# A change to a kernel

A Trainium2 kernel in Tile. Each change is traced through the code before it is run; then its result is given, and at the end why.

## The inputs

From the reference program:

~~~python
kernel_name = 'mk_flamingo_gated_d2_seqx_r4_6a84ba'
~~~

The reference program's inputs, by name, type and shape:

~~~text
x: float32 [16, 128, 256]
ctx_1024: float32 [16, 128, 256]
mask_BxSxS2_ff1: float32 [16, 128, 128]
g_xattn: float32 [2]
g_ffn: float32 [2]
L0_xattn_igate_w: float32 [8, 768]
L0_xattn_igate_b: float32 [8]
L0_xattn_fgate_w: float32 [8, 768]
L0_xattn_fgate_b: float32 [8]
L0_xattn_ln_scale: float32 [256]
L0_ffn_router_w: float32 [8, 256]
L0_ffn_expert_bias: float32 [8]
L0_ffn_w1: float32 [8, 512, 256]
L0_ffn_w3: float32 [8, 512, 256]
L0_ffn_w2: float32 [8, 256, 512]
L0_ffn_sw1: float32 [2, 512, 256]
L0_ffn_sw3: float32 [2, 512, 256]
L0_ffn_sw2: float32 [2, 256, 512]
L1_xattn_Wq: float32 [256, 256]
L1_xattn_bq: float32 [256]
L1_xattn_Wk: float32 [256, 256]
L1_xattn_bk: float32 [256]
L1_xattn_Wv: float32 [256, 256]
L1_xattn_bv: float32 [256]
L1_ffn_router_w: float32 [16, 256]
L1_ffn_correction_bias: float32 [16]
L1_ffn_gate_w: float32 [16, 256, 64]
L1_ffn_up_w: float32 [16, 256, 64]
L1_ffn_down_w: float32 [16, 64, 256]
L1_ffn_shared_gate_w: float32 [512, 256]
L1_ffn_shared_up_w: float32 [512, 256]
L1_ffn_shared_down_w: float32 [256, 512]
~~~

## The kernel

This version passes the check below. Parts that the changes do not touch are left out, as marked.

~~~python
import math
import numpy as _np
from contextlib import ExitStack
import concourse.bass as bass
import concourse.tile as tile
from concourse import mybir
from concourse.bass import ts
from concourse.masks import make_identity
from concourse._compat import with_exitstack
F32 = mybir.dt.float32
I32 = mybir.dt.int32
BF16 = mybir.dt.bfloat16
AF = mybir.ActivationFunctionType
ALU = mybir.AluOpType
AX = mybir.AxisListType
PSUM = bass.MemoryType.PSUM
P = 128
B = 16
S = 128
D = 256
KC = D // P
G = 4
GB = B // G
TG = GB * S
LN_EPS = 1e-5
# ... lines 26 to 28 left out
NSH = 2
# ... lines 30 to 33 left out
VW = 32
# ... lines 35 to 39 left out
NGRP = 4
EPG = E1 // NGRP
TOP1 = 4
NEG = -1.0e30
NT0 = (2 * B * S + E0 * (P - 1)) // P
NS0 = NT0 * P
WROW = KC * HID0
NHF = 2
BH = B // NHF
GW = EPG * H1
NT1 = (2 * BH * S + NGRP * (P - 1)) // P
NS1 = NT1 * P
XR = D + E1
@with_exitstack
def flamingo_kernel(ctx: ExitStack, tc: tile.TileContext, a: dict, out: bass.AP):
    nc = tc.nc
    sync = nc.sync
    cst = ctx.enter_context(tc.tile_pool(name="cst", bufs=1))
    res = ctx.enter_context(tc.tile_pool(name="res", bufs=1))
    ident = cst.tile([P, P], F32, name="ident")
    make_identity(nc, ident)
    mhalf = cst.tile([P, B], F32, name="mhalf")
    nc.gpsimd.memset(mhalf, -0.5)
    caus = cst.tile([P, P], F32, name="caus")
# ... lines 64 to 68 left out
    def head_mask(name, nh, dh, val):
        t = cst.tile([P, nh], F32, name=name)
        nc.gpsimd.memset(t, val)
        nc.gpsimd.affine_select(
            out=t, in_=t, compare_op=ALU.is_ge, fill=0.0, base=0,
            pattern=[[-dh, nh]], channel_multiplier=1,
        )
        nc.gpsimd.affine_select(
            out=t, in_=t, compare_op=ALU.is_ge, fill=0.0, base=dh - 1,
            pattern=[[dh, nh]], channel_multiplier=-1,
        )
        return t
    hm1 = head_mask("hm1", P // DH1, DH1, 1.0)
    hpar = cst.tile([P, 2], F32, name="hpar")
    nc.vector.tensor_reduce(hpar, hm1.rearrange("p (r j) -> p j r", j=2), AX.X, ALU.add)
    def rev_iota(name, n):
        t = cst.tile([P, n], F32, name=name)
        nc.gpsimd.iota(
            t, pattern=[[-1, n]], base=n, channel_multiplier=0,
            allow_small_or_imprecise_dtypes=True,
        )
        return t
    rev8 = rev_iota("rev8", E0)
    before = cst.tile([P, P], BF16, name="before")
# ... lines 93 to 97 left out
    onesb = cst.tile([P, P], BF16, name="onesb")
    nc.gpsimd.memset(onesb, 1.0)
    pcol = cst.tile([P, 1], F32, name="pcol")
    nc.gpsimd.iota(pcol, pattern=[[0, 1]], base=0, channel_multiplier=1, allow_small_or_imprecise_dtypes=True)
    segm = cst.tile([P, E0, B], F32, name="segm")
    nc.gpsimd.memset(segm, 1.0)
    nc.gpsimd.memset(segm[:, :, 0:1], 0.0)
    segm1 = cst.tile([P, NGRP, BH], F32, name="segm1")
    nc.gpsimd.memset(segm1, 1.0)
    nc.gpsimd.memset(segm1[:, :, 0:1], 0.0)
    tidx = cst.tile([P, P], F32, name="tidx")
# ... lines 109 to 111 left out
    iota16 = cst.tile([P, E1], F32, name="iota16")
# ... lines 113 to 115 left out
    lower = cst.tile([P, NGRP, NGRP], F32, name="lower")
# ... lines 117 to 121 left out
    x_g = [res.tile([P, GB, D], F32, name=f"x{g}") for g in range(G)]
    def new_xnT(g):
        return res.tile([P, KC, TG], F32, tag="xnT", name="xnT", bufs=4)
    def tok(ap, g):
        return ap[g * GB : (g + 1) * GB].rearrange("b s d -> s b d")
    def bc(ap, shape):
        return ap.unsqueeze(len(shape) - 1).to_broadcast(shape)
    def pick_first_max(pool, l3, n, rev, rows, key):
        m = pool.tile([P, rows], F32, tag=key + "m", name=key + "m")
        nc.vector.tensor_reduce(m, l3, AX.X, ALU.max)
        sc = pool.tile([P, rows, n], F32, tag=key + "s", name=key + "s")
# ... lines 133 to 136 left out
        r = pool.tile([P, rows], F32, tag=key + "r", name=key + "r")
        nc.vector.tensor_reduce(r, sc, AX.X, ALU.max)
        oh = pool.tile([P, rows, n], F32, tag=key + "o", name=key + "o")
        nc.vector.tensor_tensor(oh, sc, bc(r, [P, rows, n]), ALU.is_equal)
        return m, oh
    dr = ctx.enter_context(tc.tile_pool(name="dr", bufs=1, space=bass.MemoryType.DRAM))
    wp = ctx.enter_context(tc.tile_pool(name="w0", bufs=1))
    w0_stack = ExitStack()
    s2c = w0_stack.enter_context(tc.tile_pool(name="s2c", bufs=1))
    s2 = w0_stack.enter_context(tc.tile_pool(name="s2", bufs=2))
    s2p = w0_stack.enter_context(tc.tile_pool(name="s2p", bufs=1, space=PSUM))
    st1_stack = ExitStack()
    s1c = st1_stack.enter_context(tc.tile_pool(name="s1c", bufs=1))
    s1 = st1_stack.enter_context(tc.tile_pool(name="s1", bufs=2))
    ctxT_src = a["ctx_T"].rearrange("(c p) t -> p c t", p=P)
    cx_g = {}
    def load_x(g):
        sync.dma_start(out=x_g[g], in_=tok(a["x"], g))
    def load_c(g):
        t = s1.tile([P, KC, TG], F32, tag="ctxT", name="ctxT", bufs=3)
        sync.dma_start(out=t, in_=ctxT_src[:, :, ts(g, TG)])
        cx_g[g] = t
    load_x(0)
    wg = s1c.tile([P, 2, 3 * KC, 32], F32, name="wg")
    for j, n in enumerate("if"):
        sync.dma_start(out=wg[:, j], in_=a[f"L0_xattn_{n}gate_w_T"].rearrange("(c p) h -> p c h", p=P))
    gb = s1c.tile([P, 2], F32, name="gb")
# ... lines 164 to 166 left out
    gt = cst.tile([P, 4], F32, name="gt")
    sync.dma_start(out=gt[:, 0:2], in_=a["g_xattn"].partition_broadcast(P))
    sync.dma_start(out=gt[:, 2:4], in_=a["g_ffn"].partition_broadcast(P))
    bk = s1c.tile([P, KC], F32, name="bk")
    sync.dma_start(out=bk, in_=a["L1_xattn_bk"].rearrange("(c p) -> p c", p=P))
    wk = s1c.tile([P, KC, D], F32, name="wk")
    sync.dma_start(out=wk, in_=a["L1_xattn_Wk_T"].rearrange("(c p) o -> p c o", p=P))
    wv = s1c.tile([P, KC, D], F32, name="wv")
    sync.dma_start(out=wv, in_=a["L1_xattn_Wv_T"].rearrange("(c p) o -> p c o", p=P))
    bv = s1c.tile([P, D], F32, name="bv")
    sync.dma_start(out=bv, in_=a["L1_xattn_bv"].partition_broadcast(P))
    lsg = s1c.tile([P, D], F32, name="lsg")
    sync.dma_start(out=lsg, in_=a["L0_xattn_ln_scale"].partition_broadcast(P))
    cx_b = {}
    def load_v(b):
        cx = s1.tile([P, D], F32, tag="cx", name="cx", bufs=3)
        sync.dma_start(out=cx, in_=a["ctx_1024"][b])
        cx_b[b] = cx
# ... lines 185 to 188 left out
    rw0 = s2c.tile([P, KC, E0], F32, name="rw0")
    sync.dma_start(out=rw0, in_=a["L0_ffn_router_w_T"].rearrange("(c p) e -> p c e", p=P))
    rb0 = s2c.tile([P, E0], F32, name="rb0")
    sync.dma_start(out=rb0, in_=a["L0_ffn_expert_bias"].partition_broadcast(P))
    shw = []
    def load_shared(e):
        w13 = wp.tile([P, 2, KC, HID0], F32, tag=f"w13{e}", name="w13")
        for j in range(2):
            sync.dma_start(
                out=w13[:, j], in_=a[f"L0_ffn_sw{1 + 2 * j}_T"][e].rearrange("(c p) f -> p c f", p=P)
            )
        w2 = wp.tile([P, HC0, D], F32, tag=f"w2{e}", name="w2")
        sync.dma_start(out=w2, in_=a["L0_ffn_sw2_T"][e].rearrange("(c p) f -> p c f", p=P))
        shw.append((w13[:, 0], w13[:, 1], w2))
    bq = wp.tile([P, KC], F32, name="bq")
    sync.dma_start(out=bq, in_=a["L1_xattn_bq"].rearrange("(c p) -> p c", p=P))
    rw1 = wp.tile([P, KC, E1], F32, name="rw1")
    sync.dma_start(out=rw1, in_=a["L1_ffn_router_w_T"].rearrange("(c p) e -> p c e", p=P))
    rb1 = wp.tile([P, E1], F32, name="rb1")
    sync.dma_start(out=rb1, in_=a["L1_ffn_correction_bias"].partition_broadcast(P))
    m_d = [dr.tile([P, S], F32, name=f"m_d{g}") for g in range(G)]
    xn_d = dr.tile([B * S, D], F32, name="xn_d")
    kz_d = [dr.tile([P, KC, 2, TG], F32, name=f"kz_d{g}") for g in range(G)]
    va_d = [dr.tile([P, GB, NH1, VW], F32, name=f"va_d{g}") for g in range(G)]
    ys_d = dr.tile([NS0, D], F32, name="ys_d")
    xs1_d = [dr.tile([NS1, XR], F32, name=f"xs1_{h}") for h in range(NHF)]
    ys1_d = [dr.tile([NS1, D], F32, name=f"ys1_{h}") for h in range(NHF)]
    zero = cst.tile([P, XR], F32, name="zero")
    nc.gpsimd.memset(zero, 0.0)
    onesf = cst.tile([P, E0], F32, name="onesf")
# ... lines 219 to 222 left out
    tf1h = cst.tile([P, 1], F32, name="tf1h")
    nc.vector.tensor_scalar(tf1h, tf1, 0.5, None, ALU.mult)
    wgc = s1c.tile([P, 2, KC, 32], F32, name="wgc")
    nc.vector.tensor_tensor(wgc, wg[:, :, KC : 2 * KC, :], wg[:, :, 2 * KC : 3 * KC, :], ALU.add)
    vv_n = [s1c.tile([P, NH0, 2 * DH0], F32, name=f"vv{i}") for i in range(3)]
    vs_n = [s1c.tile([P, 2, NH1, VW], F32, name=f"vs{i}") for i in range(2)]
# ... lines 229 to 231 left out
    bkm = s1c.tile([P, KC, 2], F32, name="bkm")
# ... lines 233 to 240 left out
    def ln_stats(key, pool):
        g = key[1]
        mv = pool.tile([P, GB, 2], F32, name="ln_mv")
        rs = pool.tile([P, GB], F32, name="ln_rs")
        ln_g[key] = (mv, rs)
        for t in range(GB):
            st = pool.tile([P, 6], F32, name="ln_st1")
            nc.vector.bn_stats(st, x_g[g][:, t, :])
            nc.vector.bn_aggr(mv[:, t, :], st)
        nc.gpsimd.tensor_scalar(rs, mv[:, :, 1], LN_EPS, None, ALU.add)
        nc.gpsimd.tensor_tensor(rs, rs, mhalf[:, 0:GB], ALU.pow)
    def ln_apply(key, pr, xn):
        mv, rs = ln_g[key]
        for i in range(2):
            t = 2 * pr + i
            nc.vector.tensor_scalar(
                xn[:, i, :], x_g[key[1]][:, t, :], mv[:, t, 0:1], rs[:, t : t + 1], ALU.subtract, ALU.mult
            )
        ln_g[key, pr] = xn
    def ln_turn(key, pr, psum):
        if pr == 0:
            xnT_g[key] = new_xnT(key[1])
        xn = ln_g.pop((key, pr))
        tp = psum.tile([P, KC, 2, P], F32, tag="tp", name="ln_tp", bufs=2)
        for i in range(2):
            for c in range(KC):
                nc.tensor.transpose(tp[:, c, i, :], xn[:, i, ts(c, P)], ident)
        nc.scalar.copy(xnT_g[key][:, :, ts(pr, 2 * P)], tp.rearrange("p c i s -> p c (i s)"))
    def apply1(g, pr):
        ln_apply((1, g), pr, s1.tile([P, 2, D], F32, tag="xn", name="xn"))
    def apply2(g, pr):
        t = g * GB + 2 * pr
        xn = s2.tile([P, 2, D], F32, tag="xn2", name="xn2", bufs=3)
        ln_apply((2, g), pr, xn)
        sync.dma_start(out=xn_d.rearrange("(t p) d -> p t d", p=P)[:, t : t + 2, :], in_=xn)
    def gate_proj(g):
        ps = s2p.tile([P, 2, P], F32, tag="tp", name="gps", bufs=2)
        for j in range(2):
            for k in range(2 * KC):
                c = k % KC
                w_, src = (wg[:, j, c, :], xnT_g[1, g]) if k < KC else (wgc[:, j, c, :], cx_g[g])
                for i in range(GB):
                    nc.tensor.matmul(
                        ps[ts(i, 32), j, :], w_, src[:, c, ts(i, S)],
                        start=(k == 0), stop=(k == 2 * KC - 1), tile_position=(0, 32 * i),
                    )
        gate_g[g] = ps
    def gate_act(g):
        ps = gate_g[g]
        e = s1.tile([P, S], F32, name="ge")
        nc.scalar.activation(e, ps[:, 1, :], AF.Abs, bias=gb[:, 1:2])
        nc.scalar.activation(e, e, AF.Exp, scale=-1.0)
        nc.scalar.activation(e, e, AF.Ln, bias=1.0)
        mn = s1.tile([P, S], F32, name="gmn")
        nc.vector.tensor_scalar(mn, ps[:, 1, :], gb[:, 1:2], 0.0, ALU.add, ALU.min)
        gate_g[g] = (ps, e, mn)
    def gate_scan(g):
        ps, e, mn = gate_g[g]
        cs = s1.tile([P, S], F32, name="gcs")
        nc.vector.tensor_tensor_scan(cs, mn, e, 0.0, ALU.add, ALU.subtract)
        av = s1.tile([P, S], F32, name="gav")
        nc.vector.scalar_tensor_tensor(av, ps[:, 0, :], gb[:, 0:1], cs, ALU.add, ALU.subtract)
        mx = s1.tile([P, S], F32, name="gmx")
        nc.vector.tensor_tensor_scan(mx, av, av, -3.0e38, ALU.max, ALU.max)
        nc.vector.tensor_tensor(cs, cs, mx, ALU.add)
        nc.vector.tensor_scalar(mx, mx, -1.0, -0.5 * math.log(DH0), ALU.mult, ALU.add)
        sync.dma_start(out=m_d[g], in_=mx)
        gate_g[g] = (av, cs)
    def gate_turn(g):
        mt = s2p.tile([P, 2, P], F32, tag="tp", name="mt", bufs=2)
        for i, t in enumerate(gate_g[g]):
            nc.tensor.transpose(mt[:, i, :], t, ident)
        at_ = s1.tile([P, P], F32, name="gaT")
        nc.vector.tensor_copy(at_, mt[:, 0, :])
        en = s1.tile([P, GB, 32], F32, name="en")
        nc.scalar.activation(en.rearrange("p i r -> p (i r)"), mt[:, 1, :], AF.Exp, scale=-1.0)
        gate_g[g] = (at_, en)
    def k_proj(g, o):
        ps = s2p.tile([P, TG], F32, tag="e", name="kps", bufs=4)
        for c in range(KC):
            nc.tensor.matmul(
                ps, wk[:, c, ts(o, P)], cx_g[g][:, c, :], start=(c == 0), stop=(c == KC - 1)
            )
        kz = s1.tile([P, 2, TG], F32, tag="kst", name="kst")
        for j in range(2):
            nc.scalar.activation(
                kz[:, j, :], ps, AF.Identity, bias=bkm[:, o, j : j + 1], scale=hpar[:, j : j + 1]
            )
        sync.dma_start(out=kz_d[g][:, o], in_=kz)
    def v_proj(g, pr):
        ps = s2p.tile([P, 2, D], F32, tag="e", name="vps", bufs=4)
# ... lines 332 to 337 left out
        va = vs_n[pr]
# ... lines 339 to 343 left out
    def value_copy(b):
        nc.gpsimd.tensor_copy(
            vv_n[b % 3][:, :, 0:DH0], cx_b.pop(b).rearrange("p (h d) -> p h d", h=NH0)
        )
    dm_b = {}
    def mlstm_load(b):
        g, i = divmod(b, GB)
        t = s1.tile([P, NH0, S], F32, tag="dm", name="dm", bufs=3)
        sync.dma_start(out=t, in_=m_d[g][i * 32 : i * 32 + NH0, :].partition_broadcast(P))
        dm_b[b] = t
    def mlstm_decay(b, q):
        g, i = divmod(b, GB)
        t = dm_b[b]
        if q == 0:
            nc.vector.tensor_tensor(t, t, caus.unsqueeze(1).to_broadcast([P, NH0, S]), ALU.add)
        for h in (2 * q, 2 * q + 1, 2 * q + 4, 2 * q + 5):
            n = i * 32 + h
            nc.scalar.activation(t[:, h, :], t[:, h, :], AF.Exp, bias=gate_g[g][0][:, n : n + 1])
    def mlstm_scores(b, q):
        g, i = divmod(b, GB)
        if q == 0:
            hT_b[b] = s1.tile([P, 4, KC, S], F32, tag="ct", name="ct")
        ct, dm = hT_b[b], dm_b[b].rearrange("p (c r) s -> p r c s", r=4)
        qp = [s2p.tile([P, 4, S], F32, tag=f"qp{j}", name="qp")[:, 0:KC, :] for j in range(2)]
# ... lines 368 to 376 left out
    def mlstm_values(b):
        ct = hT_b.pop(b)
        vv = vv_n[b % 3]
        hp = s2p.tile([P, NH0 // 2, S], F32, tag="tp", name="hp", bufs=2)
# ... lines 381 to 386 left out
        hs = s1.tile([P, NH0 // 2, S], F32, tag="hs", name="hs")
        nc.scalar.copy(hs, hp)
        hT_b[b] = hs
    def mlstm_back(b):
        g, i = divmod(b, GB)
        hs = hT_b.pop(b)
        pb = s2p.tile([P, NH0, 2 * DH0], F32, tag="tp", name="pb", bufs=2)
# ... lines 394 to 396 left out
        nrm = s1.tile([P, NH0], F32, name="nrm")
# ... lines 398 to 401 left out
        h = s1.tile([P, NH0, DH0], F32, tag="h", name="h", bufs=3)
        nc.vector.tensor_tensor(h, pb[:, :, 0:DH0], bc(nrm, [P, NH0, DH0]), ALU.mult)
        h2 = h.rearrange("p h d -> p (h d)")
        st = s1.tile([P, 6], F32, name="hst")
        nc.vector.bn_stats(st, h2)
        mv = s1.tile([P, 2], F32, tag="hmv", name="hmv", bufs=3)
        nc.vector.bn_aggr(mv, st)
        rs = s1.tile([P, 1], F32, tag="hrs", name="hrs", bufs=3)
# ... lines 410 to 412 left out
    def mlstm_close(b):
        g, i = divmod(b, GB)
        h2, mv, rs = h_b.pop(b)
        nc.vector.scalar_tensor_tensor(h2, h2, mv[:, 0:1], lsg, ALU.subtract, ALU.mult)
        xt = x_g[g][:, i, :]
        nc.vector.scalar_tensor_tensor(xt, h2, rs, xt, ALU.mult, ALU.add)
    sh_g = {}
    def shared_gate(g, f):
        e, f_ = divmod(f, HC0)
        gp = s2p.tile([P, TG], F32, tag="e", name="gp", bufs=4)
        for c in range(KC):
            nc.tensor.matmul(
                gp, shw[e][0][:, c, ts(f_, P)], xnT_g[2, g][:, c, :], start=(c == 0), stop=(c == KC - 1)
            )
        sg = s2.tile([P, TG], F32, tag="sg", name="sg")
        nc.scalar.activation(sg, gp, AF.Silu)
        sh_g[g, f] = sg
    def shared_up(g, f):
        e, f_ = divmod(f, HC0)
        up = s2p.tile([P, TG], F32, tag="e", name="up", bufs=4)
        for c in range(KC):
            nc.tensor.matmul(
                up, shw[e][1][:, c, ts(f_, P)], xnT_g[2, g][:, c, :], start=(c == 0), stop=(c == KC - 1)
            )
        hT = s2.tile([P, TG], F32, tag="hT", name="hT", bufs=6)
        nc.vector.tensor_tensor(hT, up, sh_g[g, f], ALU.mult)
        sh_g[g, f] = hT
    def shared_down(g, e, t):
        yp = s2p.tile([P, D], F32, tag="e", name="yp", bufs=4)
        for f in range(HC0):
            nc.tensor.matmul(
                yp, sh_g[g, e * HC0 + f][:, ts(t, P)], shw[e][2][:, f, :], start=(f == 0), stop=(f == HC0 - 1)
            )
        xt = x_g[g][:, t, :]
        nc.vector.tensor_tensor(xt, yp, xt, ALU.add)
    def shared_scale(e):
        w2 = shw[e][2].rearrange("p f d -> p (f d)")
        nc.gpsimd.tensor_scalar(w2, w2, tf0, None, ALU.mult)
    lg = s2c.tile([P, B, E0], F32, name="lg0")
    def logits0(g):
        ps = s2p.tile([P, GB, E0], F32, tag="tp", name="r0ps", bufs=2)
        for i in range(GB):
            for c in range(KC):
                nc.tensor.matmul(
                    ps[:, i, :], xnT_g[2, g][:, c, ts(i, P)], rw0[:, c, :], start=(c == 0), stop=(c == KC - 1)
                )
        nc.vector.tensor_tensor(
            lg[:, ts(g, GB), :], ps, rb0.unsqueeze(1).to_broadcast([P, GB, E0]), ALU.add
        )
    si_j = [cst.tile([P, B], I32, name=f"si{j}") for j in range(2)]
    wt_j = [cst.tile([P, B], F32, name=f"wt{j}") for j in range(2)]
    ei = s2c.tile([P, NT0], I32, name="ei")
    ti = s2c.tile([P, NT0], I32, name="ti")
    def route0():
# ... lines 467 to 470 left out
        ohb = s2c.tile([P, B * E0], BF16, name="ohb")
# ... lines 472 to 475 left out
        pre = s2p.tile([P, B, E0], F32, tag="qp0", name="pre")
        nc.tensor.matmul(pre.rearrange("p t e -> p (t e)"), before, ohb, start=True, stop=True)
        tot = s2p.tile([P, B, E0], F32, tag="qp1", name="tot")
        nc.tensor.matmul(tot.rearrange("p t e -> p (t e)"), onesb, ohb, start=True, stop=True)
        yield
        tt = s2c.tile([P, E0, B], F32, name="tt")
        nc.vector.tensor_copy(tt, tot.rearrange("p t e -> p e t"))
        inc = s2c.tile([P, E0, B], F32, name="inc")
# ... lines 484 to 487 left out
        nt = s2c.tile([P, E0], I32, name="nt")
        nc.vector.tensor_scalar(nt, inc[:, :, B - 1], float(P - 1), None, ALU.add)
        nc.vector.tensor_scalar(nt, nt, 7, None, ALU.logical_shift_right)
        ntf = s2c.tile([P, E0], F32, name="ntf")
        nc.vector.tensor_copy(ntf, nt)
        end = s2c.tile([P, E0], F32, name="end")
# ... lines 494 to 500 left out
        slot = s2c.tile([P, B, E0], F32, name="slot")
        nc.vector.tensor_tensor(slot, pre, inc.rearrange("p e t -> p t e"), ALU.add)
        tp = s2p.tile([P, 2, NT0], F32, tag="e", name="tok", bufs=4)
        los = []
        def add_tokens(n, lo, hi):
            for t in range(B // 2):
                nc.tensor.matmul(
                    tp.rearrange("p k i -> p (k i)"), lo[:, t, :],
                    hi[:, n % 2 * B // 2 + t].rearrange("p k i -> p (k i)"),
                    start=(n == 0 and t == 0), stop=(n == 3 and t == B // 2 - 1),
                )
        for j, oh in enumerate((oh1, oh2)):
            pr = s2c.tile([P, B, E0], F32, tag=("pas", "pbs")[j], name=f"pr{j}")
            nc.vector.tensor_tensor(pr, oh, slot, ALU.mult)
            sf = s2c.tile([P, B], F32, name=f"sf{j}")
            nc.vector.tensor_reduce(sf, pr, AX.X, ALU.add)
            nc.vector.tensor_copy(si_j[j], sf)
            qi = s2c.tile([P, B], I32, name=f"qi{j}")
            nc.vector.tensor_scalar(qi, si_j[j], 7, None, ALU.logical_shift_right)
            qf = s2c.tile([P, B], F32, name=f"qf{j}")
# ... lines 521 to 523 left out
            hi = s2c.tile([P, B, 2, NT0], BF16, name=f"hi{j}")
# ... lines 525 to 532 left out
            for q in range(2):
                lo = s2c.tile([P, B // 2, P], BF16, tag="lo", name="lo", bufs=2)
# ... lines 535 to 544 left out
        tf = s2c.tile([P, NT0], F32, name="tf")
        nc.vector.tensor_scalar(tf, tp[:, 1, :], float(P), None, ALU.mult)
        nc.vector.tensor_tensor(ti, tf, tp[:, 0, :], ALU.add)
        yield
        cm = s2c.tile([P, NT0, E0], F32, name="cm")
# ... lines 550 to 552 left out
        ef = s2c.tile([P, NT0], F32, name="ef")
# ... lines 554 to 564 left out
    def gather0(b, j, yg):
        nc.gpsimd.indirect_dma_start(
            out=yg, out_offset=None,
            in_=ys_d[:, :], in_offset=bass.IndirectOffsetOnAxis(ap=si_j[j][:, b : b + 1], axis=0),
            bounds_check=NS0 - 1,
        )
        return yg
    def add0(b, yg):
        xt = x_g[b // GB][:, b % GB, :]
        for j in range(2):
            nc.vector.scalar_tensor_tensor(xt, yg[j], wt_j[j][:, b : b + 1], xt, ALU.mult, ALU.add)
    kz_g, va_g, masks = {}, {}, {}
    def load_mask(g, mb):
        sync.dma_start(
            out=mb, in_=a["mask_BxSxS2_ff1"][g * GB : (g + 1) * GB].rearrange("b q k -> q b k")
        )
        nc.gpsimd.tensor_scalar(mb, mb, -1.0, 1.0, ALU.mult, ALU.add)
        nc.gpsimd.tensor_scalar(mb, mb, 10000.0, 0.0, ALU.mult, ALU.add)
        masks[g] = mb
    units = {}
    def at(step, place, *fs):
        units.setdefault((step, place), []).extend(fs)
    def run(step, place):
        for f, *args in units.pop((step, place), ()):
            f(*args)
    r0 = route0()
    def pump0(n):
        for _ in range(n):
            next(r0, None)
    NB = G * GB
    ENG = {nc.tensor.engine, nc.vector.engine, nc.scalar.engine, nc.gpsimd.engine}
# ... lines 596 to 613 left out
    for g in range(G):
        for e in range(NSH) if g < G - 1 else (1,):
            todo += [((shared_gate, g, f), (shared_up, g, f)) for f in range(e * HC0, (e + 1) * HC0)]
            todo += [((shared_down, g, e, t), (shared_down, g, e, t + 1)) for t in range(0, GB, 2)]
# ... lines 618 to 635 left out
    for k in range(8):
        at(*divmod(3 * (NB + 2) + 2 + k, 3), (pump0, 2))
    last = max(k[0] for k in units)
    we_stack = ExitStack()
    with tc.manual_schedule(engines=ENG):
        for b in range(-4, last + 1):
            if 0 <= b < NB:
                if b == GB:
                    load_c(G - 1)
                if b + 2 < NB:
                    load_v(b + 2)
                value_copy(b)
                mlstm_scores(b, 0)
            run(b, 0)
            if 0 <= b < NB:
                mlstm_scores(b, 1)
            if 0 <= b - 1 < NB:
                mlstm_values(b - 1)
            if 0 <= b + 1 < NB:
                mlstm_decay(b + 1, 0)
            if 0 <= b - 2 < NB:
                mlstm_close(b - 2)
            run(b, 1)
            if 0 <= b - 1 < NB:
                mlstm_back(b - 1)
            if 0 <= b + 1 < NB:
                mlstm_decay(b + 1, 1)
            run(b, 2)
            if 0 <= b + 2 < NB:
                mlstm_load(b + 2)
            if b == NB + 1:
                st1_stack.close()
                we = we_stack.enter_context(tc.tile_pool(name="we", bufs=1))
                w1e = we.tile([P, E0 * WROW], F32, name="w1e")
                w3e = we.tile([P, E0 * WROW], F32, name="w3e")
                w2e = we.tile([P, E0 * WROW], F32, name="w2e")
                for e in range(E0):
                    for w_, n in ((w1e, "w1"), (w3e, "w3"), (w2e, "w2")):
# ... lines 674 to 676 left out
                        )
    assert not units
    def tile_load(i):
        xt = s2.tile([P, D], F32, tag="xt", name="xt", bufs=4)
        nc.gpsimd.indirect_dma_start(
            out=xt, out_offset=None,
            in_=xn_d[:, :], in_offset=bass.IndirectOffsetOnAxis(ap=ti[:, i : i + 1], axis=0),
            bounds_check=B * S - 1,
        )
        xt_i[i] = xt
    xt_i = {}
    def tile_in(i):
        if i + 2 < NT0:
            tile_load(i + 2)
        xt = xt_i.pop(i)
        tp = s2p.tile([P, KC, P], F32, tag="tp", name="xtp", bufs=2)
        for c in range(KC):
            nc.tensor.transpose(tp[:, c, :], xt[:, ts(c, P)], ident)
        xT = s2.tile([P, KC, P], F32, tag="xT", name="xT", bufs=3)
        nc.vector.tensor_copy(xT, tp)
        return xT
    def tile_up(i, xT):
# ... lines 699 to 702 left out
        gp = s2p.tile([P, HID0], F32, tag="e", name="tgp", bufs=4)
        up = s2p.tile([P, HID0], F32, tag="e", name="tup", bufs=4)
# ... lines 705 to 710 left out
        sg = s2.tile([P, HID0], F32, tag="sg", name="tsg")
        nc.scalar.activation(sg, gp, AF.Silu)
        h = s2.tile([P, HID0], F32, tag="hT", name="h", bufs=6)
        nc.vector.tensor_tensor(h, up, sg, ALU.mult)
        return i, ev, h
    def tile_down(i, ev, h):
        tp = s2p.tile([P, HC0, P], F32, tag="tp", name="htp", bufs=2)
        for f in range(HC0):
            nc.tensor.transpose(tp[:, f, :], h[:, ts(f, P)], ident)
        hT = s2.tile([P, HC0, P], F32, tag="hT", name="thT", bufs=6)
        nc.scalar.copy(hT, tp)
        yp = s2p.tile([P, D], F32, tag=f"qp{i % 2}", name="typ")
        for f in range(HC0):
# ... lines 724 to 726 left out
        ys = s2.tile([P, D], F32, tag="ys", name="ys")
# ... lines 728 to 733 left out
    kz0 = wp.tile([P, KC, 2, TG], F32, tag="w131", name="kz0")
    sync.dma_start(out=kz0, in_=kz_d[0])
    va0 = wp.tile([P, 2, NH1, VW], F32, tag="w21", name="va0")
    sync.dma_start(out=va0, in_=va_d[0][:, 0:2])
    kz_g[0], va_g[0, 0] = kz0, va0
    mb0 = wp.tile([P, GB, S], F32, name="mb0")
    load_mask(0, mb0)
    wq = wp.tile([P, KC, D], F32, name="wq")
# ... lines 742 to 746 left out
    for i in range(NT0):
        cur = tile_up(i, xTs.pop(0))
        if i + 2 < NT0:
            xTs.append(tile_in(i + 2))
        if pend is not None:
            tile_down(*pend)
        pend = cur
    tile_down(*pend)
    we_stack.close()
    with tc.manual_schedule(engines=ENG):
        g = G - 1
        yg = {}
        for b in range(GB):
            yg[b] = [
                gather0(b, 0, s2.tile([P, D], F32, tag="xt", name="yg", bufs=4)),
                gather0(b, 1, s2.tile([P, 2, D], F32, tag="xn2", name="yg", bufs=3)[:, 0, :]),
# ... lines 763 to 772 left out
        for pr in range(2):
            ln_apply(("q", 0), pr, s2.tile([P, 2, D], F32, tag="sg", name="xn_q"))
# ... lines 775 to 777 left out
    w4 = ctx.enter_context(tc.tile_pool(name="w4", bufs=1))
    w3_stack = ExitStack()
    s3 = w3_stack.enter_context(tc.tile_pool(name="s3", bufs=2))
    s3p = w3_stack.enter_context(tc.tile_pool(name="s3p", bufs=1, space=PSUM))
    def load_k(g):
        kz_g[g] = s3.tile([P, KC, 2, TG], F32, tag="kz", name="kz")
        sync.dma_start(out=kz_g[g], in_=kz_d[g])
    def load_va(g, pr):
        va_g[g, pr] = s3.tile([P, 2, NH1, VW], F32, tag="va", name="va", bufs=3)
        sync.dma_start(out=va_g[g, pr], in_=va_d[g][:, 2 * pr : 2 * pr + 2])
    def new_mask():
        return s3.tile([P, GB, S], F32, tag="mb", name="mb")
    load_va(0, 1)
    wsh = wp.tile([P, 2, KC, SC1 * P], F32, tag="w130", name="wsh")
    wsg, wsu = wsh[:, 0], wsh[:, 1]
    wsd = wp.tile([P, SC1, D], F32, tag="w20", name="wsd")
    wgu = w4.tile([P, KC * NGRP * 2 * GW], F32, name="wgu")
    wrd = w4.tile([P, RC1 * D], F32, name="wrd")
    def load_ws(t, n):
        sync.dma_start(out=t, in_=a[f"L1_ffn_shared_{n}_w_T"].rearrange("(c p) f -> p c f", p=P))
    def load_w(c):
        for j, n in enumerate(("gate", "up")):
            src = a[f"L1_ffn_{n}_w_T"].rearrange("(c p) (g f) -> p c g f", p=P, g=NGRP)
            dst = wgu.rearrange("p (c g j f) -> p c g j f", c=KC, g=NGRP, j=2)
            sync.dma_start(out=dst[:, c, :, j, :], in_=src[:, c])
    def load_wd():
        sync.dma_start(
            out=wrd.rearrange("p (c o) -> p c o", c=RC1),
            in_=a["L1_ffn_down_w"].rearrange("(c p) o -> p c o", p=P),
        )
    xr_h = [w4.tile([P, BH, XR], F32, name=f"xr{h}") for h in range(NHF)]
    sel_h = [w4.tile([P, BH, NGRP], F32, name=f"sel{h}") for h in range(NHF)]
    NR = P // VW
    HQ = NH1 // NR
    def big(name):
        return s3p.tile([P, TG], F32, tag="e", name=name, bufs=2)
    qT_g, route_g = {}, {}
    sc_b, mx_b, cp_b, pT_b = {}, {}, {}, {}
    def q_proj(g, o):
        if o == 0:
            qT_g[g] = s3.tile([P, KC, TG], F32, tag="qT", name="qT")
        ps = big("qps")
        for c in range(KC):
            nc.tensor.matmul(
                ps, wq[:, c, ts(o, P)], xnT_g["q", g][:, c, :], start=(c == 0), stop=(c == KC - 1)
            )
        nc.vector.tensor_scalar(
            qT_g[g][:, o, :], ps, bq[:, o : o + 1], -1.0 / math.sqrt(DH1), ALU.add, ALU.mult
        )
    def scores(b):
        g, i = divmod(b, GB)
        mx_b[b] = s3.tile([P, NH1], F32, tag="mx", name="mx", bufs=3)
        sp = [s3p.tile([P, KC, 2, S], F32, tag=f"sp{r}", name=f"sp{r}") for r in range(NR)]
        for c in range(KC):
            for r in range(NR):
                rows = ts(r, VW)
                nc.tensor.matmul(
                    sp[r][:, c], qT_g[g][rows, c, ts(i, S)], kz_g[g][rows, c, :, ts(i, S)],
                    start=True, stop=True,
                )
        return sp
    def softmax(b, r, sp):
        g, i = divmod(b, GB)
        sc = s3.tile([P, HQ, S], F32, tag="sc", name="sc", bufs=7)
        mx = mx_b[b]
        for k in range(HQ):
            n = r * HQ + k
            nc.vector.tensor_tensor_reduce(
                out=sc[:, k, :], in0=sp[:, k // 2, k % 2, :], in1=masks[g][:, i, :],
                scale=1.0, scalar=3.0e38, op0=ALU.add, op1=ALU.min, accum_out=mx[:, n : n + 1],
            )
        for k in range(HQ):
            n = r * HQ + k
            nc.scalar.activation(sc[:, k, :], sc[:, k, :], AF.Exp, scale=-1.0, bias=mx[:, n : n + 1])
        sc_b[b, r] = sc
    def turn(b, r):
        sc = sc_b.pop((b, r))
        tp = s3p.tile([P, HQ, S], F32, tag="tp", name="tp", bufs=2)
        for k in range(HQ):
            nc.tensor.transpose(tp[:, k, :], sc[:, k, :], ident)
        pT = s3.tile([P, HQ, S], F32, tag="pT", name="pT", bufs=4)
        if r % 2 == 0:
            nc.scalar.copy(pT, tp)
        else:
            nc.vector.tensor_copy(pT, tp)
        pT_b[b, r] = pT
    def values(b):
        g, i = divmod(b, GB)
        cp = s3p.tile([P, NR, S], F32, tag="tp", name="cp", bufs=2)
        for r in range(NR):
            pT = pT_b.pop((b, r))
            for k in range(HQ):
                nc.tensor.matmul(
                    cp[ts(k, VW), r, :], va_g[g, i // 2][:, i % 2, r * HQ + k, :], pT[:, k, :],
                    start=True, stop=True, tile_position=(0, k * VW),
                )
        cT = s3.tile([P, NR, S], F32, tag="cT", name="cT")
        nc.scalar.copy(cT, cp)
        cp_b[b] = cT
    def close(b):
        g, i = divmod(b, GB)
        cT = cp_b.pop(b)
        pv = s3p.tile([P, NH1, VW], F32, tag="tp", name="pv", bufs=2)
        for q in range(NR):
            nc.tensor.transpose(
                pv[:, ts(q, HQ), :].rearrange("p h d -> p (h d)"), cT[:, q, :], ident
            )
        rd = s3.tile([P, NH1], F32, name="rd")
        nc.vector.reciprocal(rd, pv[:, :, DH1])
        nc.vector.tensor_scalar(rd, rd, tx1, None, ALU.mult)
        o = s3.tile([P, NH1, DH1], F32, name="o", bufs=1)
        nc.vector.tensor_tensor(o, pv[:, :, 0:DH1], bc(rd, [P, NH1, DH1]), ALU.mult)
        xt = x_g[g][:, i, :]
        nc.gpsimd.tensor_tensor(xt, xt, o.rearrange("p h d -> p (h d)"), ALU.add)
    hs_g = {}
    def shared4_gate(g, f):
        gp = big("sgp")
        for c in range(KC):
            nc.tensor.matmul(
                gp, wsg[:, c, ts(f, P)], xnT_g["m", g][:, c, :], start=(c == 0), stop=(c == KC - 1)
            )
        th = s3.tile([P, TG], F32, tag="th", name="th")
        nc.scalar.activation(th, gp, AF.Tanh, scale=0.5)
        hs_g[g, f] = (th, gp)
    def shared4_up(g, f):
        up = big("sup")
        for c in range(KC):
            nc.tensor.matmul(
                up, wsu[:, c, ts(f, P)], xnT_g["m", g][:, c, :], start=(c == 0), stop=(c == KC - 1)
            )
        th, gp = hs_g[g, f]
        h = s3.tile([P, TG], F32, tag="hs4", name="hs4", bufs=5)
        nc.vector.scalar_tensor_tensor(h, th, 1.0, gp, ALU.add, ALU.mult)
        nc.vector.tensor_tensor(h, h, up, ALU.mult)
        hs_g[g, f] = h
    def shared4_down(g, t):
        yp = big("yps")[:, 0:D]
        for f in range(SC1):
            nc.tensor.matmul(
                yp, hs_g[g, f][:, ts(t, P)], wsd[:, f, :], start=(f == 0), stop=(f == SC1 - 1)
            )
        xt = x_g[g][:, t, :]
        nc.vector.scalar_tensor_tensor(xt, yp, tf1h, xt, ALU.mult, ALU.add)
    def route4(g):
# ... lines 922 to 928 left out
        hf, t0 = divmod(g * GB, BH)
        scr = s3.tile([P, GB, E1], F32, name="scr")
# ... lines 931 to 936 left out
        sb = s3.tile([P, GB, E1], F32, name="sb")
        nc.vector.tensor_tensor(sb, scr, rb1.unsqueeze(1).to_broadcast([P, GB, E1]), ALU.add)
        yield
        R = GB * NGRP
        pair = sb.rearrange("p t (q e) -> p (t q) e", e=2)
        pm = s3.tile([P, R, 2], F32, name="pm")
        nc.vector.tensor_reduce(pm.rearrange("p r q -> p (r q)"), pair, AX.X, ALU.max)
        pa = s3.tile([P, R, 2], F32, name="pa")
        nc.vector.tensor_reduce(pa.rearrange("p r q -> p (r q)"), pair, AX.X, ALU.add)
        gs = s3.tile([P, GB, NGRP], F32, name="gs")
        gs2 = gs.rearrange("p t g -> p (t g)")
        nc.vector.tensor_reduce(gs2, pm, AX.X, ALU.add)
        g2 = s3.tile([P, R], F32, name="g2")
# ... lines 950 to 955 left out
        c1 = s3.tile(shp, F32, name="c1")
        nc.vector.tensor_tensor(c1, other, own, ALU.is_ge)
        nc.vector.tensor_tensor(c1, c1, lower.unsqueeze(1).to_broadcast(shp), ALU.mult)
        c2 = s3.tile(shp, F32, name="c2")
        nc.vector.tensor_tensor(c2, other, own, ALU.is_gt)
        nc.vector.tensor_tensor(c1, c1, c2, ALU.max)
        rank = s3.tile([P, R], F32, name="rank")
# ... lines 963 to 968 left out
        m8 = s3.tile([P, GB, 8], F32, name="m8")
        i8 = s3.tile([P, GB, 8], mybir.dt.uint32, name="i8")
# ... lines 971 to 974 left out
        if8 = s3.tile([P, GB, TOP1], F32, name="if8")
        nc.vector.tensor_copy(if8, i8[:, :, 0:TOP1])
        oh = s3.tile([P, GB, TOP1, E1], F32, name="oh", bufs=1)
# ... lines 978 to 985 left out
        den = s3.tile([P, GB], F32, name="den")
# ... lines 987 to 992 left out
    def sort4(hf):
        sel = sel_h[hf]
        shp = [P, BH, NGRP, NGRP]
        pc = s3.tile(shp, F32, tag="so4", name="pc", bufs=1)
# ... lines 997 to 999 left out
        pn = s3.tile([P, BH, NGRP], F32, name="pn", bufs=1)
        nc.vector.tensor_reduce(pn.rearrange("p t g -> p (t g)"), pc.rearrange("p t g h -> p (t g) h"), AX.X, ALU.add)
        selb = s3.tile([P, BH * NGRP], BF16, name="selb", bufs=1)
# ... lines 1003 to 1007 left out
        nc.tensor.matmul(pre, before, selb, start=True, stop=True)
# ... lines 1009 to 1011 left out
        oh = [s3.tile([P, BH, NGRP], F32, name=f"oh1_{j}", bufs=1) for j in range(2)]
        nc.vector.scalar_tensor_tensor(oh[0], pn, 0.0, sel, ALU.is_equal, ALU.mult)
        nc.vector.tensor_tensor(oh[1], sel, oh[0], ALU.subtract)
        tt = s3.tile([P, NGRP, BH], F32, name="tt1", bufs=1)
        nc.vector.tensor_copy(tt, tot.rearrange("p (t g) -> p g t", g=NGRP))
        inc = s3.tile([P, NGRP, BH], F32, name="inc1", bufs=1)
# ... lines 1018 to 1022 left out
        nt = s3.tile([P, NGRP], I32, name="nt1", bufs=1)
        nc.vector.tensor_scalar(nt, inc[:, :, BH - 1], float(P - 1), None, ALU.add)
        nc.vector.tensor_scalar(nt, nt, 7, None, ALU.logical_shift_right)
        ntf = s3.tile([P, NGRP], F32, name="ntf1", bufs=1)
        nc.vector.tensor_copy(ntf, nt)
        end = s3.tile([P, NGRP], F32, name="end1", bufs=1)
# ... lines 1029 to 1033 left out
        slot = s3.tile([P, BH, NGRP], F32, name="slot1", bufs=1)
# ... lines 1035 to 1038 left out
        for j in range(2):
            pr = s3.tile([P, BH, NGRP], F32, tag="pr1", name="pr1", bufs=1)
            nc.vector.tensor_tensor(pr, oh[j], slot, ALU.mult)
            sf = s3.tile([P, BH], F32, name="sf1", bufs=1)
            nc.vector.tensor_reduce(sf, pr, AX.X, ALU.add)
            si = w4.tile([P, BH], I32, name=f"si1_{hf}{j}")
# ... lines 1045 to 1050 left out
        cm = s3.tile([P, NT1, NGRP], F32, name="cm1", bufs=1)
# ... lines 1052 to 1054 left out
        ef = s3.tile([P, NT1], F32, name="ef1", bufs=1)
        nc.vector.tensor_reduce(ef, cm, AX.X, ALU.add)
        nc.vector.tensor_scalar(ef, ef, float(NGRP - 1), None, ALU.min)
        og = w4.tile([P, NT1, NGRP], F32, name=f"og1_{hf}")
# ... lines 1059 to 1063 left out
        ei = w4.tile([P, NT1], I32, name=f"ei1_{hf}")
        nc.vector.tensor_copy(ei, ef)
        ei_h[hf] = ei
    def scatter(hf, t, j):
        ins = nc.gpsimd.indirect_dma_start(
            out=xs1_d[hf][:, :],
            out_offset=bass.IndirectOffsetOnAxis(ap=idx_h[hf][j][:, t : t + 1], axis=0),
            in_=xr_h[hf][:, t, :], in_offset=None, bounds_check=NS1 - 1,
        )
        tc.declare_no_dep(ins.ins, group=f"scatter1_{hf}", reason="slots are distinct")
        tc.add_to_no_dep_group(f"scatter1_{hf}", ins.ins)
    xt_i, xT_i, h_i, hT_i = {}, {}, {}, {}
    def tile_load(n):
        if n < NHF * NT1:
            hf, i = divmod(n, NT1)
            xt = s3.tile([P, XR], F32, tag="xt1", name="xt1", bufs=3)
            sync.dma_start(out=xt, in_=xs1_d[hf][ts(i, P), :])
            xt_i[n] = xt
    def tile_in(n):
        if n >= NHF * NT1:
            return
        hf, i = divmod(n, NT1)
        xt = xt_i.pop(n)
        wg = s3.tile([P, EPG, NGRP], F32, tag="wg1", name="wg1", bufs=4)
# ... lines 1088 to 1091 left out
        w = s3.tile([P, EPG], F32, tag="wt1", name="wt1", bufs=4)
        tp = s3p.tile([P, KC, P], F32, tag="tp", name="xtp1", bufs=2)
        for c in range(KC):
            nc.tensor.transpose(tp[:, c, :], xt[:, ts(c, P)], ident)
        xT = s3.tile([P, HQ, S], F32, tag="pT", name="xT1", bufs=4)[:, 0:KC, :]
        nc.vector.tensor_copy(xT, tp)
        nc.vector.tensor_reduce(w, wg, AX.X, ALU.add)
        xT_i[n] = (xT, w)
    def tile_up(n):
        hf, i = divmod(n, NT1)
# ... lines 1102 to 1112 left out
        th = s3.tile([P, HQ * S], F32, tag="sc", name="th1", bufs=7)[:, 0:GW]
# ... lines 1114 to 1116 left out
        h = s3.tile([P, HQ * S], F32, tag="sc", name="h1", bufs=7)[:, 0:GW]
        nc.vector.tensor_tensor(h, gu[:, GW : 2 * GW], th, ALU.mult)
        h_i[n] = (ev, h)
    def tile_turn(n):
        if not 0 <= n < NHF * NT1:
            return
        ev, h = h_i.pop(n)
        tp = s3p.tile([P, 2, P], F32, tag="tp", name="htp1", bufs=2)
        for f in range(2):
            nc.tensor.transpose(tp[:, f, :], h[:, ts(f, P)], ident)
        hT = s3.tile([P, HQ, S], F32, tag="sc", name="hT1", bufs=7)[:, 0:2, :]
        nc.scalar.copy(hT, tp)
        hT_i[n] = (ev, hT)
    def tile_down(n):
        if not 0 <= n < NHF * NT1:
            return
        ev, hT = hT_i.pop(n)
# ... lines 1134 to 1138 left out
        ys = s3.tile([P, NR * S], F32, tag="cT", name="ys1")[:, 0:D]
        nc.vector.tensor_copy(ys, yp)
        hf, i = divmod(n, NT1)
        sync.dma_start(out=ys1_d[hf][ts(i, P), :], in_=ys)
    def tile_step(n):
        if n == 0:
            for k in range(3):
                tile_load(k)
            tile_in(0)
            tile_in(1)
        tile_load(n + 3)
        if n < NHF * NT1:
            tile_up(n)
        tile_down(n - 2)
        tile_turn(n - 1)
        tile_in(n + 2)
    def gather(hf, t):
        b = hf * BH + t
        xt = x_g[b // GB][:, b % GB, :]
        for j in range(2):
            yg = s3.tile([P, D], F32, tag="yg1", name="yg1", bufs=5)
            nc.gpsimd.indirect_dma_start(
                out=yg, out_offset=None,
                in_=ys1_d[hf][:, :], in_offset=bass.IndirectOffsetOnAxis(ap=idx_h[hf][j][:, t : t + 1], axis=0),
                bounds_check=NS1 - 1,
            )
            nc.vector.tensor_tensor(xt, xt, yg, ALU.add)
    def apply3(key, pr):
        if key[0] == "m":
            hf, t0 = divmod(key[1] * GB + 2 * pr, BH)
            ln_apply(key, pr, xr_h[hf][:, t0 : t0 + 2, 0:D])
        else:
            ln_apply(key, pr, s3.tile([P, 2, D], F32, name="ln_xn2", bufs=2))
    yg_b = {}
    def gather_b(b):
        yg_b[b] = [gather0(b, j, s3.tile([P, D], F32, tag="yg1", name="yg0", bufs=5)) for j in range(2)]
    def add_b(b):
        add0(b, yg_b.pop(b))
    def pump(g, n=1):
        if g not in route_g:
            route_g[g] = route4(g)
        for _ in range(n):
            next(route_g[g], None)
    def pump_sort(hf, n=1):
        if ("s", hf) not in route_g:
            route_g["s", hf] = sort4(hf)
        for _ in range(n):
            next(route_g["s", hf], None)
    for g in range(G):
        q, m, s0 = ("q", g), ("m", g), GB * g
        for i in range(GB if g else 0):
            p = 3 * (s0 - 5) + i - 1 + 2 * (g == 1)
            at(*divmod(p, 3), (gather_b, s0 + i))
            at(*divmod(p + 2, 3), (add_b, s0 + i))
        if g == 0:
            at(-1, 0, (ln_turn, q, 0, s3p), (ln_turn, q, 1, s3p))
        else:
            at(s0 - 3, 0, (ln_stats, q, s3))
            at(s0 - 3, 2, (apply3, q, 0))
# ... lines 1198 to 1203 left out
        at(s0 + 5, 2, (ln_stats, m, s3))
        at(s0 + 6, 0, (apply3, m, 0))
        at(s0 + 6, 1, (ln_turn, m, 0, s3p), (apply3, m, 1))
        at(s0 + 6, 2, (ln_turn, m, 1, s3p))
        at(s0 + 7, 0, (shared4_gate, g, 0))
        at(s0 + 7, 1, (pump, g))
        at(s0 + 7, 2, (pump, g, 2))
        at(s0 + 8, 0, (pump, g, 2))
        at(s0 + 8, 1, (pump, g, 2))
        at(s0 + 8, 2, (pump, g))
        n = 3 * (s0 + 7) + 1
        for f in range(SC1):
            at(*divmod(n + 2 * f, 3), (shared4_up, g, f))
            if f + 1 < SC1:
                at(*divmod(n + 2 * f + 1, 3), (shared4_gate, g, f + 1))
        n += 2 * SC1
        for t in range(0, GB, 2):
            at(*divmod(n + t // 2 - 1, 3), (shared4_down, g, t), (shared4_down, g, t + 1))
    for b, f in enumerate(
        ((load_ws, wsg, "gate"), (load_ws, wsu, "up"), (load_ws, wsd, "down"), (load_w, 0), (load_w, 1), (load_wd,))
    ):
        at(1 + b, 2, f)
    at(13, 0, (pump_sort, 0, 1))
    at(13, 1, (pump_sort, 0, 2))
    at(13, 2, (pump_sort, 0, 2))
    at(14, 0, (pump_sort, 0, 2))
    at(14, 1, (pump_sort, 0, 2))
    for k in range(BH):
        at(14 + (k + 2) // 3, (k + 2) % 3, (scatter, 0, k, 0), (scatter, 0, k, 1))
    m = ("m", G - 1)
    at(GB * G + 1, 2, (ln_stats, m, s3))
    hooks = {
        0: [(apply3, m, 0), (apply3, m, 1)], 1: [(ln_turn, m, 0, s3p), (ln_turn, m, 1, s3p)],
        2: [(pump, G - 1, 1)], 3: [(pump, G - 1, 2)], 4: [(pump, G - 1, 2)], 5: [(pump, G - 1, 2)],
        6: [(pump, G - 1, 1), (pump_sort, 1, 1)], 7: [(pump_sort, 1, 2)], 8: [(pump_sort, 1, 2)],
        9: [(pump_sort, 1, 4)],
    }
    for k in range(BH):
        hooks[10 + k] = [(scatter, 1, k, 0), (scatter, 1, k, 1)]
        hooks[NT1 + 4 + k] = [(gather, 0, k)]
    with tc.manual_schedule(engines=ENG):
        for b in range(-1, NB + 3):
            if b >= 0 and b % GB == 0:
                if 0 < b < NB:
                    load_va(b // GB, 1)
            if b >= 0 and b // GB + 1 < G:
                g = b // GB + 1
                if b % GB == 1:
                    load_k(g)
                elif b % GB == 2:
                    load_mask(g, new_mask())
                elif b % GB == 3:
                    load_va(g, 0)
            old = b - 1 if 0 < b <= NB else None
            sp = scores(b) if 0 <= b < NB else None
            if 0 <= b - 2 < NB:
                values(b - 2)
            for hf in range(2):
                for r in range(2 * hf, 2 * hf + 2):
                    if old is not None:
                        turn(old, r)
                for r in range(2 * hf, 2 * hf + 2):
                    if sp:
                        softmax(b, r, sp[r])
                run(b, hf)
            if 0 <= b - 2 < NB:
                close(b - 2)
            run(b, 2)
        for i in range(NHF * NT1 + 2):
            tile_step(i)
            for f, *args in hooks.get(i, ()):
                f(*args)
        g, k = G - 1, 0
        for f in range(SC1):
            shared4_gate(g, f)
            shared4_up(g, f)
            if f:
                gather(1, k)
                gather(1, k + 1)
                k += 2
        for t in range(GB):
            shared4_down(g, t)
            if k < BH:
                gather(1, k)
                k += 1
        for hf in range(NHF):
            for g in range(hf * G // NHF, (hf + 1) * G // NHF):
                sync.dma_start(out=tok(out, g), in_=x_g[g])
    w3_stack.close()
def _t(v):
    return v.swapaxes(-1, -2)
def _gate_cols(v):
    w = _t(v)
    return _np.concatenate([w, w, _np.zeros((w.shape[0], 16), w.dtype)], axis=1)
def _gate_rows(v):
    return _np.tile(_np.concatenate([v, v, _np.zeros(16, v.dtype)]), GB)
def _heads(v):
    w = v.reshape(v.shape[:-1] + (4, KC, 2, DH1))
    return w.swapaxes(-4, -3).reshape(v.shape)
_LAYOUT = {
    "x": ("x", None),
    "ctx_1024": ("ctx_1024", None),
    "ctx_T": ("ctx_1024", lambda v: v.reshape(B * S, D).T),
    "mask_BxSxS2_ff1": ("mask_BxSxS2_ff1", None),
    "g_xattn": ("g_xattn", None),
    "g_ffn": ("g_ffn", None),
    "L0_xattn_igate_w_T": ("L0_xattn_igate_w", _gate_cols),
    "L0_xattn_igate_b": ("L0_xattn_igate_b", _gate_rows),
    "L0_xattn_fgate_w_T": ("L0_xattn_fgate_w", _gate_cols),
    "L0_xattn_fgate_b": ("L0_xattn_fgate_b", _gate_rows),
    "L0_xattn_ln_scale": ("L0_xattn_ln_scale", None),
    "L0_ffn_router_w_T": ("L0_ffn_router_w", _t),
    "L0_ffn_expert_bias": ("L0_ffn_expert_bias", None),
    "L0_ffn_w1_T": ("L0_ffn_w1", _t),
    "L0_ffn_w3_T": ("L0_ffn_w3", _t),
    "L0_ffn_w2_T": ("L0_ffn_w2", _t),
    "L0_ffn_sw1_T": ("L0_ffn_sw1", _t),
    "L0_ffn_sw3_T": ("L0_ffn_sw3", _t),
    "L0_ffn_sw2_T": ("L0_ffn_sw2", _t),
    "L1_xattn_Wq_T": ("L1_xattn_Wq", lambda v: _heads(_t(v))),
# ... lines 1324 to 1337 left out
def kernel(**inputs):
# ... lines 1339 to 1345 left out
    for name, (src, lay) in _LAYOUT.items():
        v = _np.asarray(inputs[src])
        v = _np.ascontiguousarray(v if lay is None else lay(v))
        arrays[f"in_{name}_dram"] = v
        aps[name] = nc.dram_tensor(
            f"in_{name}_dram", v.shape, _mybir.dt.from_np(v.dtype), kind="ExternalInput"
        ).ap()
    out = nc.dram_tensor("out_0_dram", (B, S, D), F32, kind="ExternalOutput").ap()
# ... lines 1354 to 1358 left out
~~~

## The check

Each version is built for the chip and then run in the instruction-level simulator with its race detector on. The run must end, and the outputs must be finite and agree with the reference within bounds. A version can fail by a data race, a semaphore race, a deadlock, NaN or inf, wrong values, a read of memory that it has not written, or a refusal by the build. The simulator fills memory that was never written with NaN and refuses most reads of bytes that still belong to an earlier tile. Tile gives a tile its slot at its first write; tiles of one tag take their slots in the order in which the code first writes them, while other ready work may be reordered; a deadlock over slots is found when the kernel is built.

## Change 1, to the kernel above

~~~diff
--- before.py
+++ after.py
@@ -856,10 +856,7 @@
         for k in range(HQ):
             nc.tensor.transpose(tp[:, k, :], sc[:, k, :], ident)
         pT = s3.tile([P, HQ, S], F32, tag="pT", name="pT", bufs=4)
-        if r % 2 == 0:
-            nc.scalar.copy(pT, tp)
-        else:
-            nc.vector.tensor_copy(pT, tp)
+        nc.scalar.copy(pT, tp)
         pT_b[b, r] = pT
     def values(b):
         g, i = divmod(b, GB)
@@ -1256,15 +1253,15 @@
                     load_va(g, 0)
             old = b - 1 if 0 < b <= NB else None
             sp = scores(b) if 0 <= b < NB else None
-            if 0 <= b - 2 < NB:
-                values(b - 2)
             for hf in range(2):
-                for r in range(2 * hf, 2 * hf + 2):
-                    if old is not None:
-                        turn(old, r)
+                if old is not None:
+                    turn(old, 2 * hf)
+                    turn(old, 2 * hf + 1)
                 for r in range(2 * hf, 2 * hf + 2):
                     if sp:
                         softmax(b, r, sp[r])
+                if hf == 0 and 0 <= b - 2 < NB:
+                    values(b - 2)
                 run(b, hf)
             if 0 <= b - 2 < NB:
                 close(b - 2)
~~~

### Trace

1. The diff, in its order.
 - Hunk 1, `turn(b, r)`: the copy of `tp` (PSUM, s3p tag "tp", bufs=2) into `pT` (SBUF, s3 tag "pT", bufs=4) goes to ScalarE for every `r`. Before, odd `r` went to VectorE. Shapes are unchanged, [P, HQ, S] F32.
 - Hunk 2a, main loop: `values(b - 2)` is removed from its place between `scores(b)` and the `hf` loop. It reads four "pT" tiles and writes `cp` (tag "tp") and `cT`.
 - Hunk 2b: the inner `turn` loop is unrolled to `turn(old, 2 * hf)` and `turn(old, 2 * hf + 1)`.
 - Hunk 2c: `values(b - 2)` is added after the softmaxes of `hf == 0`, before `run(b, 0)`. Semaphores are all generated by the framework; none is written by hand.

2. Sizes. `NR = P // VW` = 128 // 32 = 4. `cp[ts(k, VW), r, :]` fills partitions in strips of 32, and `softmax` pairs `k // 2, k % 2` with `sp` of shape [P, KC, 2, S], so `HQ` = KC * 2 = 4. One "tp" tile is 4 * 128 * 4 = 2048 bytes per partition, one full bank. PSUM in s3p as printed: "e" 2, "sp0" to "sp3" 4, "tp" 2, which is 8 banks. The change adds no tile and no tag, so space is the same as before.

3. Hunk 1, legality. `nc.scalar.copy(pT, tp)` reads F32 PSUM and writes F32 SBUF. The Trainium skill's PSUM page gives ScalarE reads of PSUM in any dtype, and even `r` already takes this path. The value copied is identical. Could the copy on ScalarE race with the transposes of the next `turn`? A "tp" slot is reused only after its readers. Nothing fails in this hunk alone.

4. Hunk 2b. For hf = 0 the calls are turn(old, 0) and turn(old, 1); for hf = 1 they are turn(old, 2) and turn(old, 3). The same calls in the same order as the loop gave, with the same guard. This closes at once.

5. Hunk 2c, coverage. `values(b - 2)` still runs once for each b - 2 from 0 to NB - 1, as the loop reaches b = NB + 2 - 1 + 1 - 1 = NB + 1, plus one trip more at NB + 2. Correction of that count: `range(-1, NB + 3)` ends at b = NB + 2, and NB - 1 is served at b = NB + 1. `close(b - 2)` follows after the `hf` loop and pops `cp_b[b - 2]`, which `values(b - 2)` has set earlier in the same trip. Host dictionaries: `turn(b - 1, r)` sets `pT_b[b - 1, r]`, and `values(b - 2)` pops keys of b - 2. No KeyError.

6. Slots of "pT" by hand. The loop sits under `tc.manual_schedule(engines=ENG)`, with TensorE, VectorE, ScalarE and GpSimd in `ENG`, so each follows the code order.
 - b = -1, 0: `old` is None, no "pT" tile.
 - b = 1: old = 0. turn(0, 0), turn(0, 1), turn(0, 2), turn(0, 3) write pT slots 0, 1, 2, 3. `values(-1)` is skipped by its guard. All four slots are live, awaiting `values(0)`.
 - b = 2: old = 1. `scores(2)`, then turn(1, 0) asks for a fifth "pT" tile.
 The question: who frees a slot for it? The only readers of the four tiles of block 0 are the matmuls `cp[ts(k, VW), r, :], va_g[...], pT[:, k, :]` in `values(0)`. Before the change `values(0)` stood ahead of turn(1, 0). It now stands after turn(1, 0), turn(1, 1), softmax(2, 0) and softmax(2, 1).

7. Could TensorE run ahead to `values(0)` while ScalarE waits? TensorE's order at b = 2 is scores(2), 4 transposes of turn(1, 0), 4 transposes of turn(1, 1), then the matmuls of `values(0)`. The transposes write only `tp` and read `sc`, so they do not need a "pT" slot. A wait of ScalarE on `pT` alone would therefore not stop TensorE, and the late place of `values` is not yet fatal by this argument.

8. Slots of "tp", the next resource. `cp = s3p.tile([P, NR, S], F32, tag="tp", name="cp", bufs=2)` takes the same tag as the transposes. At b = 2 the sequence of "tp" first writes is:
 - tp(1, 0): one slot, call it A, once any older user has drained;
 - tp(1, 1): slot B;
 - cp(0): needs A or B back.
 A is freed by `nc.scalar.copy(pT, tp)` of turn(1, 0), and B by the same line of turn(1, 1). The first copy writes pT(1, 0), which needs one of the slots of pT(0, 0..3). The second copy is behind the first on ScalarE and needs another of them.

9. The cycle written out:
 - the copy in turn(1, 0) waits for a "pT" slot, hence for the matmuls of `values(0)` on pT(0, 0) or another tile of block 0;
 - the first matmul of `values(0)` writes `cp`, hence waits for a "tp" slot;
 - a "tp" slot is released only by the copy in turn(1, 0) or turn(1, 1).
 Both "tp" slots and all four "pT" slots are held. No partial progress exists: even the r = 0 matmuls, which would free pT(0, 0), write `cp` first.

10. Would another schedule escape? Placing cp(0) before tp(1, 0) would escape, but tiles of one tag are first written in code order, and TensorE's order is fixed here. Would the old split of odd `r` on VectorE have helped? VectorE's copy of turn(1, 1) would also need a "pT" slot, so B stays held. Hunk 1 is thus not the cause; it merely puts both waits on ScalarE. No other tile use intervenes, since `run(2, 0)` comes after `values(0)`.

11. Later trips. b = 3 up to b = NB would meet the same arrangement: four "pT" tiles of b - 2 live when turn(b - 1, 0) asks for one. At b = NB + 1 = 17, `old` is None and `values(15)` would be free. The left out lines of `tile_in`, `route4` and `sort4` act after this point or hold no slot that could be returned here.

12. Weighing. Space, operand legality, coverage and values show nothing wrong. The cycle between "pT" (bufs=4) and "tp" (bufs=2) at b = 2 is certain on every order that keeps the code order of a tag. A cycle over slots is found while the kernel is built, so nothing is simulated and neither races nor numbers are reached. The forecast is a deadlock, met at the build, with the copy of turn(1, 0) and the `cp` of values(0) waiting on each other.

Verdict before the run: it deadlocks (chance of passing: 2 in 100).

### Result

The version deadlocked.

~~~text
DeadlockException: Deadlock detected!
Tile va_5022 (needed by I-5023, InstDMACopy from kernel.py::787) is waiting for a slot of tag 'va' (without tag= or offset=, a tile's tag is its name) of pool 's3' (bufs=3); all of that tag's slots are held by va_4103, va_4461, va_4608.
Tile kz_5371 (needed by I-5372, InstDMACopy from kernel.py::784) is waiting for a slot of tag 'kz' (without tag= or offset=, a tile's tag is its name) of pool 's3' (bufs=2); all of that tag's slots are held by kz_4224, kz_4723.
Tile mb_5538 (needed by I-5539, InstDMACopy from kernel.py::578) is waiting for a slot of tag 'mb' (without tag= or offset=, a tile's tag is its name) of pool 's3' (bufs=2); all of that tag's slots are held by mb_4325, mb_4869.
Tile pT_4347 (needed by I-4348, InstTensorCopy from kernel.py::859) is waiting for a slot of tag 'pT' (without tag= or offset=, a tile's tag is its name) of pool 's3' (bufs=4); all of that tag's slots are held by pT_4244, pT_4251, pT_4294, pT_4301.
Tile cp_4374 (needed by I-4375, InstMatmult from kernel.py::867) is waiting for a slot of tag 'tp' of pool 's3p' (bufs=2); all of that tag's slots are held by tp_4342, tp_4349.
If the tiles on a line above must be live at the same time, raise bufs= for their tag or give some of them another tag.
  line 1351, in kernel: with _tile.TileContext(nc) as tc:
~~~

## Trying a fix

Steps 6 to 9 found it: pT_4347 lacks one of four "pT" slots, while cp_4374, whose matmuls would free one, lacks a "tp" slot held by tp_4342 and tp_4349. values(b - 2) must precede turn(b - 1, 0); moving the turns keeps its late place.

~~~diff
--- before.py
+++ after.py
@@ -1255,7 +1255,4 @@
             sp = scores(b) if 0 <= b < NB else None
             for hf in range(2):
-                if old is not None:
-                    turn(old, 2 * hf)
-                    turn(old, 2 * hf + 1)
                 for r in range(2 * hf, 2 * hf + 2):
                     if sp:
@@ -1263,4 +1260,7 @@
                 if hf == 0 and 0 <= b - 2 < NB:
                     values(b - 2)
+                if old is not None:
+                    turn(old, 2 * hf)
+                    turn(old, 2 * hf + 1)
                 run(b, hf)
             if 0 <= b - 2 < NB:
~~~

`values(b - 2)` now consumes its four "pT" tiles before the next four are requested, and `cp` comes before the new transposes. The new risk is "sc": four old tiles plus two new ones make six live in the first half; two turns free two, then two softmaxes make six again. That fits bufs=7. The "sp" reads stay after `scores(b)`, and no space is added. A slot cycle through left-out lines remains possible but unlikely. Chance of passing: 93 in 100.

The patched version passed the check.

The pass confirms that the slot cycle is gone; the patched version was not run on a chip. The patch cures it but gives up part of the change: `values` no longer follows the first two turns. It also puts softmaxes ahead of turns for `hf` 1, which no run shows to be needed. "must precede" is too strong: one more "pT" slot would break the cycle, if SBUF has room. The forecast's sentence on a slot cycle through left-out lines cannot be checked against the print.

## Why change 1 failed

The deciding rule is stated with the check: tiles of one tag are first written in code order, so `cp` cannot overtake transposes placed before it. Before the change, `values(b - 2)` stood ahead of the `hf` loop. Its `cp` took a "tp" slot first, and its matmuls released the "pT" tiles before the next turns' copies asked for them.

On a chip. The build stops while the instructions are being ordered, so no program exists and nothing reaches a chip.

The trace in hindsight. The forecast was right, by the right cause. Steps 8 and 9 decided it. Step 10 says "No other tile use intervenes"; `softmax(2, 0)` and `softmax(2, 1)` each first write an "sc" tile between `turn(1, 1)` and `values(0)`. They take no "pT" or "tp" slot, so the cycle stands. Step 11 speaks of left out lines of `tile_in`, `route4` and `sort4`. They have no part at b = 2: `pump` for g = 0 starts at step 7, `pump_sort` at 13, and `tile_in` runs after the loop. The patched version bears out step 10's finding that hunk 1 is not the cause: it has the copy on ScalarE for every `r`.

To carry over. When a consumer call is moved past producers in a software-pipelined loop, count the live slots of the tag it frees and of the tag its own output needs: if the producers placed before the consumer hold every slot of its output's tag, and can release none without a slot that only the consumer frees, the build finds a cycle.
